# A change to a kernel

A Trainium2 kernel in raw Bass for eight cores. Each change is traced through the code before it is run; then its result is given, and at the end why.

## The inputs

The reference program's inputs, by name, type and shape, before any split over the cores:

~~~text
L0_attn_hidden_states: float32 [8, 1024, 128]
L0_attn_norm_w: float32 [128]
L0_attn_norm_b: float32 [128]
L0_attn_in_proj_w: float32 [512, 128]
L0_attn_conv_w: float32 [256, 1, 4]
L0_attn_conv_b: float32 [256]
L0_attn_x_proj_w: float32 [96, 256]
L0_attn_dt_proj_w: float32 [256, 64]
L0_attn_dt_proj_b: float32 [256]
L0_attn_A_log: float32 [256, 16]
L0_attn_D: float32 [256]
L0_attn_out_proj_w: float32 [128, 256]
L0_ffn_mix_kernel: float32 [3, 128]
L0_ffn_W1: float32 [9, 128, 32]
L0_ffn_b1: float32 [9, 32]
L0_ffn_W2: float32 [9, 32, 128]
L0_ffn_b2: float32 [9, 128]
L0_ffn_Wo1: float32 [128, 32]
L0_ffn_bo1: float32 [32]
L0_ffn_Wo2: float32 [32, 9]
L0_ffn_bo2: float32 [9]
L0_ffn_gamma: float32 [128]
L0_ffn_beta: float32 [128]
~~~

## The kernel

This version passes the check below. Parts that the changes do not touch are left out, as marked.

~~~python
import numpy as np
import concourse.bass as bass
from concourse import mybir
from contextlib import ExitStack
f32 = mybir.dt.float32
bf16 = mybir.dt.bfloat16
ALU = mybir.AluOpType
ACT = mybir.ActivationFunctionType
AX = mybir.AxisListType
CORES, SEQ, DM = 8, 1024, 128
DI, DS, DC, DR = 256, 16, 4, 64
PATHS, PW = 9, 32
P = 128
TILES = SEQ // P
BLK = DI // P
DW = 32
NP = P // DW
J = P // DW
NG = DS // NP
EPS = 1e-5
CH = [152, 248, 248, 248, 128]
NC = len(CH)
TM = max(CH)
START = [sum(CH[:c]) for c in range(NC + 1)]
W = BLK * NG
UNITS = NC * W
DVE_N = (0, 1)
ST_RING = 3
YC_RING = 4
SUM_LAG = 2
AHEAD = 2
TR_TILES = [(0, 2), (2, 4), (4, 6), (6, 7), (7, 8)]
OUT_TILES = [(0, 1), (1, 3), (3, 5), (5, 7), (7, 8)]
FFN_TILES = [None, (0, 2), (2, 4), (4, 6), (6, 8)]
FFNS = [c for c in range(NC) if FFN_TILES[c]]
HEAD = dict(ident=P, wxz=2 * DI, convb=BLK, normw=1, normb=1, alog=BLK * J * NG, dpar=BLK, mix=3, b1=3,
            wo2=PATHS, bo2=PATHS, desc=PATHS)
MID = dict(xpw=BLK * (DR + 2 * DS), dtw=DI, bsel=2 * P, ssum=DW)
TAIL = dict(wo=BLK * DM, w1=PATHS * PW + PW, w2=3 * DM, gamma=DM, beta=DM, pathsel=3 * P)
BEFORE = dict(TRANSPOSE=-12, PROJ_XA=-11, PROJ_XB=-10, SILU=-10, PROJ_DBL=-9, PROJ_DT=-8, SOFT=-7, POOL_SOFT=-6,
              PROJ_Z=-7, PROJ_B=-3)
PAST = dict(GATE0=-3, GATE1=1, OUT=2, STAT1=2, ROOT1=3, NORM1=3, X1T=4, X1B=4, MIX=5, HB=6, HA=7, HA_ACT=7,
            SCORES=7, CHOOSE=7, CHOICE=8, KEEP=9, DVE_KEEP=9, SECOND=10, STAT2=10, ROOT2=11, NORM2=11, ROOT3=12,
            NORM3=12)
LATE = 2
STEPS = UNITS + 14
BANK = dict(transpose=0, x=0, dbl=0, dt=0, z=0, out=1, x1t=1, mix=1, HB=1, HA=0, scores=1, choice=1, MA=0, MB=1, Y=0)
PROLOGUE = [("transpose", 0, 0), ("xa", 0, 0), ("xb", 0, 1), ("transpose", 1, 0), ("dbl", 0, 1), ("dt", 0, 1),
            ("x", 1, 0), ("z", 0, 1), ("z", 1, 0)]
def before(c, name):
    return W * c + BEFORE[name] + LATE * (c == 1 and name != "PROJ_B")
def past(c, name):
    return W * (c + 1) + PAST[name]
def bank_orders():
    order = [(i - 100, 0, 0, name, c, bank) for i, (name, c, bank) in enumerate(PROLOGUE)]
    done = [(name, c) for name, c, _ in PROLOGUE]
    for c in range(NC):
        jobs = [("dt", "PROJ_DT"), ("dbl", "PROJ_DBL"), ("x", "PROJ_XA"), ("z", "PROJ_Z"), ("transpose", "TRANSPOSE")]
# ... lines 59 to 68 left out
BANK_JOBS = bank_orders()
JOB_AT = {job: (b, i) for b, jobs in enumerate(BANK_JOBS) for i, job in enumerate(jobs)}
LN_GROUPS = [[(0, 2), (2, 4), (4, 8)], OUT_TILES, [t for t in FFN_TILES if t], [t for t in FFN_TILES if t]]
def unit(s):
    return s // W, s // NG % BLK, s % NG
def on_dve(s):
    return s % NG in DVE_N
def dve_made(s):
    return sum(on_dve(i) for i in range(s + 1))
def pool_made(s):
    return s + 1 - dve_made(s)
class Steps:
    def __init__(self, eng, sem):
        self.eng, self.sem, self.count = eng, sem, 0
    def did(self, ins):
        ins.then_inc(self.sem, 1)
        self.count += 1
    def wait(self):
        self.eng.wait_ge(self.sem, self.count)
def build(nc, x_in, head_in, convw_in, mid_in, tail_in, out):
    x_tok = x_in.rearrange("(n p) m -> p n m", p=P)
    out_tok = out.rearrange("(n p) m -> p n m", p=P)
    dt_dram = [nc.dram_tensor(f"dt_rows{c}", [DW, J * BLK * CH[c]], f32, kind="Internal").ap() for c in range(NC)]
    du_dram = [nc.dram_tensor(f"du_rows{c}", [DW, J * BLK * CH[c]], f32, kind="Internal").ap() for c in range(NC)]
    bc_dram = [nc.dram_tensor(f"bc_rows{c}", [NP, 2 * NG * CH[c]], f32, kind="Internal").ap() for c in range(NC)]
    with ExitStack() as ctx:
        def sb(name, shape, dt=f32):
            return ctx.enter_context(nc.sbuf_tensor(name, shape, dt))
        def ps(name, shape, dt=f32):
            return ctx.enter_context(nc.psum_tensor(name, shape, dt))
        def sem(name):
            return ctx.enter_context(nc.semaphore(name))
# ... lines 101 to 103 left out
        def part(tile, widths, name):
            names = list(widths)
            start = sum(widths[n] for n in names[:names.index(name)])
            return tile[:, start:start + widths[name]]
# ... lines 108 to 115 left out
        convr = sb("convr", [1, DC * DI])
        wcx = sb("wcx", [P, DC, DI])
# ... lines 118 to 122 left out
        ones = sb("ones", [1, P])
# ... lines 124 to 131 left out
        zs = sb("zs", [P, BLK, SEQ])
# ... lines 133 to 160 left out
        dec = [ps(f"dec{i}", [P, 1024]) for i in range(2)]
        by_bank = ps("by_bank", [P, 1024])
# ... lines 163 to 165 left out
        head_loaded = sem("head_loaded")
        convr_loaded = sem("convr_loaded")
        mid_loaded = sem("mid_loaded")
        tail_loaded = sem("tail_loaded")
        pads_ready = sem("pads_ready")
# ... lines 171 to 174 left out
        conv_full = sem("conv_full")
# ... lines 176 to 188 left out
        bc_loaded = [sem(f"bc_loaded{c}") for c in range(NC)]
        dt_loaded = [sem(f"dt_loaded{c}") for c in range(NC)]
        du_loaded = [sem(f"du_loaded{c}") for c in range(NC)]
        rep_full = sem("rep_full")
        rep_copied = sem("rep_copied")
        b_full = sem("b_full")
        u_ready = sem("u_ready")
        z_ready = sem("z_ready")
# ... lines 197 to 203 left out
        dve_prod = sem("dve_prod")
# ... lines 205 to 219 left out
        block = ctx.enter_context(nc.Block())
        def tok(c):
            return slice(START[c], START[c + 1])
        def full(name, c):
            b, i = JOB_AT[name, c]
            return bank_full[b], i + 1
        def freed(name, c):
            b, i = JOB_AT[name, c]
            return bank_free[b], i + 1
        def bank_of(name, c):
            return banks[JOB_AT[name, c][0]]
        def free_sem(name, c):
            return bank_free[JOB_AT[name, c][0]]
        def full_sem(name, c):
            return bank_full[JOB_AT[name, c][0]]
        def x_jobs(c):
            return [("xa", c), ("xb", c)] if c == 0 else [("x", c)]
        def packed(tile, c):
            return tile[:, 0:BLK * CH[c]].rearrange("p (k t) -> p k t", k=BLK)
        def replicas(tile, c):
            return tile[:, c % 2, 0:J * BLK * CH[c]].rearrange("p (j k t) -> p j k t", j=J, k=BLK)
        def bc_of(c):
            return bc_rep[:, c % 2, 0:2 * NG * CH[c]].rearrange("p (w n t) -> p w n t", w=2, n=NG)
        def segments(s):
            t = CH[s // W]
            return st[:, s % (ST_RING * NG), 0:J * (1 + t)].rearrange("p (j t) -> p j t", j=J)
        def decays_of(s):
            t = CH[s // W]
            return dec[s % 2][:, 0:J * (1 + t)].rearrange("p (j t) -> p j t", j=J)
        def products_of(s):
            t = CH[s // W]
            return yc[:, s % YC_RING, 0:J * t].rearrange("p (j t) -> p j t", j=J)
        def y_of(c):
            return y_bank[:, 0:CH[c]]
        def halves(bank, t):
            return bank[:, 0:BLK * t].rearrange("p (k t) -> p k t", k=BLK)
        def first_rep(bank):
            return bank[:, :].rearrange("p (j t) -> p j t", j=J)[:, :, 0:CH[0]]
        @block.sync
        def _(sp):
            sp.dma_start(xt[:, 0:2, :], x_tok[:, 0:2, :]).then_inc(x_loaded[0], 16)
            sp.dma_start(convr[:, :], convw_in.unsqueeze(0).rearrange("o i d -> o (i d)")).then_inc(convr_loaded, 16)
            sp.dma_start(head[:, :], head_in).then_inc(head_loaded, 16)
            sp.dma_start(xt[:, 2:4, :], x_tok[:, 2:4, :]).then_inc(x_loaded[1], 16)
            sp.dma_start(mid[:, :], mid_in).then_inc(mid_loaded, 16)
            sp.dma_start(xt[:, 4:, :], x_tok[:, 4:, :]).then_inc(x_loaded[2], 16)
            sp.dma_start(tail[:, :], tail_in).then_inc(tail_loaded, 16)
            def store_bc(c):
                sp.wait_ge(*freed("dbl", c))
                sp.dma_start(bc_dram[c].rearrange("n (w t) -> (n w) t", w=2 * NG),
                             xd[DR:DR + 2 * DS, c % 2, 0:CH[c]]).then_inc(bc_stored, 16)
            def replicate_bc(c):
                sp.wait_ge(bc_stored, 16 * (c + 1))
                if c >= 2:
                    sp.wait_ge(pool_prod, pool_made(W * (c - 1) - 1))
                    sp.wait_ge(cmul_done, W * (c - 1))
                sp.dma_start(bc_rep[:, c % 2, 0:2 * NG * CH[c]],
                             bc_dram[c].unsqueeze(1).broadcast_to([NP, DW, 2 * NG * CH[c]])
                             ).then_inc(bc_loaded[c], 16)
            def store_dt(c):
                sp.wait_ge(dt_ready, c + 1)
                sp.dma_start(dt_dram[c].rearrange("d (j q) -> (d j) q", j=J), dtv[:, 0:BLK * CH[c]]).then_inc(dt_stored, 16)
            def store_du(c):
                sp.wait_ge(du_ready, c + 1)
                sp.dma_start(du_dram[c].rearrange("d (j q) -> (d j) q", j=J), duv[:, 0:BLK * CH[c]]).then_inc(du_stored, 16)
            def spread(tile, dram, c, loaded):
                if c > 0:
                    sp.dma_start(tile[:, c % 2, 0:J * BLK * CH[c]],
                                 dram[c].unsqueeze(0).broadcast_to([NP, DW, J * BLK * CH[c]])).then_inc(loaded[c], 16)
                    return
                for n in range(NP):
                    sp.dma_start(replicas(tile, c)[DW * n:DW * (n + 1), :, 1, :],
                                 dram[c].rearrange("d (j k t) -> d j k t", j=J, k=BLK)[:, :, 1, :]
                                 ).then_inc(loaded[c], 16)
            def replicate_dt(c):
                sp.wait_ge(dt_stored, 16 * (c + 1))
                if c >= 2:
                    sp.wait_ge(decay_done, W * (c - 1))
                spread(dt_rep, dt_dram, c, dt_loaded)
            def replicate_du(c):
                sp.wait_ge(du_stored, 16 * (c + 1))
                if c >= 2:
                    sp.wait_ge(dve_prod, dve_made(W * (c - 1) - 1))
                    sp.wait_ge(pool_prod, pool_made(W * (c - 1) - 1))
                spread(du_rep, du_dram, c, du_loaded)
            def store(c):
                a, b = FFN_TILES[c]
                sp.wait_ge(out_ready, FFNS.index(c) + 1)
                sp.dma_start(out_tok[:, a:b, :], y_out[:, a:b, :]).then_inc(out_stored, 16)
# ... lines 309 to 325 left out
        def _(pe):
            mm = nc.tensor.matmul
            def take(name, c):
                b, i = JOB_AT[name, c]
                if i > 0:
                    pe.wait_ge(bank_free[b], i)
                return banks[b]
            def transpose_tokens(c):
                pe.wait_ge(hn_ready, min(c, 2) + 1)
                bank = take("transpose", c)
                a, b = TR_TILES[c]
                for i, t in enumerate(range(a, b)):
                    last = nc.tensor.transpose(bank[:, i * P:(i + 1) * P], hn[:, t, :], ident[:, :])
                last.then_inc(full_sem("transpose", c), 1)
            def convolve(c, k, cols):
                for i in range(DC):
                    last = mm(cols, wcx[:, i, k * P:(k + 1) * P], ht[:, START[c] + i:START[c + 1] + i],
                              start=i == 0, stop=i == DC - 1)
                return last
            def project_first_x(k):
                name = ("xa", "xb")[k]
                bank = take(name, 0)
                pe.wait_ge(*freed("transpose", 0))
                pe.wait_ge(wcx_ready, k + 1)
                pe.wait_ge(pads_ready, 1)
                convolve(0, k, bank[:, 0:CH[0]]).then_inc(full_sem(name, 0), 1)
            def project_xa(c):
                bank = halves(take("x", c), CH[c])
                pe.wait_ge(*freed("transpose", c))
                convolve(c, 0, bank[:, 0, :])
            def project_xb(c):
                bank = halves(bank_of("x", c), CH[c])
                convolve(c, 1, bank[:, 1, :]).then_inc(full_sem("x", c), 1)
            def project_z(c):
                bank = halves(take("z", c), CH[c])
                for k in range(BLK):
                    last = mm(bank[:, k, :], wxz[:, DI + k * P:DI + (k + 1) * P],
                              ht[:, DC - 1 + START[c]:DC - 1 + START[c + 1]], start=True, stop=True)
                last.then_inc(full_sem("z", c), 1)
            def project_dbl(c):
                if c == 0:
                    pe.wait_ge(mid_loaded, 16)
                bank = take("dbl", c)
                for job in x_jobs(c):
                    pe.wait_ge(*freed(*job))
                for k in range(BLK):
                    last = mm(bank[0:DR + 2 * DS, 0:CH[c]], xpw[:, k, :], u[:, k, tok(c)],
                              start=k == 0, stop=k == BLK - 1)
                last.then_inc(full_sem("dbl", c), 1)
            def project_dt(c):
                bank = halves(take("dt", c), CH[c])
                pe.wait_ge(*freed("dbl", c))
                rows = DR + 2 * DS + 1
                for k in range(BLK):
                    last = mm(bank[:, k, :], dtw[0:rows, k * P:(k + 1) * P], xd[0:rows, c % 2, 0:CH[c]],
                              start=True, stop=True)
                last.then_inc(full_sem("dt", c), 1)
            def replicate_first(tile, bank):
                for j in range(J):
                    last = mm(first_rep(bank)[:, j, :], selrep[:, j, :, :].rearrange("p n d -> p (n d)"),
                              packed(tile, 0)[:, 0, :], start=True, stop=True)
                last.then_inc(rep_full, 1)
            def project_b(c):
                pe.wait_ge(*freed("dbl", c))
                if c == 0:
                    pe.wait_ge(rep_copied, 2)
                else:
                    pe.wait_ge(dve_prod, dve_made(W * c - 1))
                for i in range(len(DVE_N)):
                    last = mm(b_bank[:, i * CH[c]:(i + 1) * CH[c]], bsel[DR:DR + 2 * DS, i, :],
                              xd[DR:DR + 2 * DS, c % 2, 0:CH[c]], start=True, stop=True)
                last.then_inc(b_full, 1)
            def sum_states(s):
                c, k, n = unit(s)
                y = y_of(c)
                if n == 0:
                    if s == 0:
                        pe.wait_ge(diag_ready, 1)
                    else:
                        pe.wait_ge(gate_done, s // NG)
                    mm(y, diag_d[:, k, :], u[:, k, tok(c)], start=True, stop=False)
                pe.wait_ge(cmul_done, s + 1)
                for j in range(J):
                    last = mm(y_bank[DW * j:DW * j + DW, 0:CH[c]], ssum[:, :], products_of(s)[:, j, :],
                              start=False, stop=n == NG - 1)
                last.then_inc(ysum_done, 1)
            def project_out(c):
# ... lines 413 to 415 left out
                a, b = OUT_TILES[c]
                pe.wait_ge(x_loaded[0 if b <= 2 else 1 if b <= 4 else 2], 16)
                pe.wait_ge(gate_done, BLK * (c + 1))
                for i, t in enumerate(range(a, b)):
# ... lines 420 to 424 left out
            def transpose_x1(c):
                bank = take("x1t", c)
                pe.wait_ge(*freed("out", c))
                a, b = OUT_TILES[c]
                for i, t in enumerate(range(a, b)):
                    last = nc.tensor.transpose(bank[:, i * P:(i + 1) * P], x1[:, t, :], ident[:, :])
                last.then_inc(full_sem("x1t", c), 1)
            def mix_tokens(c):
                bank = take("mix", c)
                pe.wait_ge(*freed("x1t", c))
                if c == FFNS[0]:
                    pe.wait_ge(mix_ready, 1)
                a = FFN_TILES[c][0] * P
                for i in range(3):
                    last = mm(bank[:, 0:2 * P], diag_mix[:, i, :], x1t[:, a + i:a + i + 2 * P],
                              start=i == 0, stop=i == 2)
                last.then_inc(full_sem("mix", c), 1)
            def hidden_last(c):
                bank = take("HB", c)
                pe.wait_ge(*freed("mix", c))
                mm(bank[0:2 * PW, 0:2 * P], w1[:, 2 * P:2 * P + 2 * PW], xm[:, :], start=True, stop=True
                   ).then_inc(full_sem("HB", c), 1)
            def hidden(c):
                bank = halves(take("HA", c), 2 * P)
                pe.wait_ge(*freed("mix", c))
                for k in range(2):
                    last = mm(bank[:, k, :], w1[:, k * P:(k + 1) * P], xm[:, :], start=True, stop=True)
                last.then_inc(full_sem("HA", c), 1)
            def scores(c):
                bank = take("scores", c)
                pe.wait_ge(*freed("HB", c))
                for i in range(2):
                    last = mm(bank[:, i * PATHS:(i + 1) * PATHS], tanh_t[PW:2 * PW, i * P:(i + 1) * P],
                              wo2[PW:2 * PW, :], start=True, stop=True)
                last.then_inc(full_sem("scores", c), 1)
            def choice(c):
                bank = take("choice", c)
                pe.wait_ge(*freed("scores", c))
                for i in range(2):
                    last = mm(bank[PW:PW + PATHS, i * P:(i + 1) * P], hot[:, i, :], ident[:, :], start=True, stop=True)
                last.then_inc(full_sem("choice", c), 1)
            def masks(c):
                bank = halves(take("MA", c), 2 * P)
                pe.wait_ge(choice_copied, FFNS.index(c) + 1)
                if c == FFNS[0]:
                    pe.wait_ge(pathsel_ready, 1)
                for k in range(2):
                    last = mm(bank[:, k, :], pathsel[PW:PW + PATHS, k, :], oh_t[PW:PW + PATHS, :],
                              start=True, stop=True)
                last.then_inc(full_sem("MA", c), 1)
                bank = take("MB", c)
                mm(bank[0:PW, 0:2 * P], pathsel[PW:PW + PATHS, 2, 0:PW], oh_t[PW:PW + PATHS, :],
                   start=True, stop=True).then_inc(full_sem("MB", c), 1)
            def second(c):
                bank = take("Y", c)
                pe.wait_ge(*freed("MA", c))
                pe.wait_ge(*freed("MB", c))
                a, b = FFN_TILES[c]
                for i, t in enumerate(range(a, b)):
                    cols, span = bank[:, i * DM:(i + 1) * DM], slice(i * P, (i + 1) * P)
                    mm(cols, ident[:, :], x1[:, t, :], start=True, stop=False)
                    for k in range(2):
                        mm(cols, hid[:, k, span], w2[:, k, :], start=False, stop=False)
                    last = mm(cols, hid8[0:PW + PATHS, span], w2[0:PW + PATHS, 2, :], start=False, stop=True)
                last.then_inc(full_sem("Y", c), 1)
            pe.wait_ge(warm_ready, 1)
            for _ in range(2):
                mm(y_bank, warm[:, 0:P], warm, start=True, stop=True)
            pe.wait_ge(ones_ready, 1)
            pe.wait_ge(convr_loaded, 16)
            for i in range(2):
                last = mm(dec[0][:, 512 * i:512 * (i + 1)], ones[:, :], convr[:, 512 * i:512 * (i + 1)],
                          start=True, stop=True)
            last.then_inc(conv_full, 1)
            pe.wait_ge(head_loaded, 16)
            transpose_tokens(0)
            project_first_x(0)
            project_first_x(1)
            transpose_tokens(1)
            project_dbl(0)
            project_dt(0)
            project_xa(1)
            pe.wait_ge(selrep_ready, 1)
            pe.wait_ge(dt_ready, 1)
            replicate_first(dtv, dec[1])
            pe.wait_ge(du_ready, 1)
            replicate_first(duv, by_bank)
            project_b(0)
            project_xb(1)
            project_z(0)
            project_z(1)
            for s in range(STEPS):
                if 0 <= s - SUM_LAG < UNITS:
                    sum_states(s - SUM_LAG)
                for c in range(1, NC):
                    if s == before(c, "PROJ_B"):
                        project_b(c)
                for c in range(NC):
                    if c in FFNS:
                        if s == past(c, "KEEP"):
# ... lines 525 to 544 left out
                for c in range(1, NC):
                    if s == before(c, "PROJ_DBL"):
                        project_dbl(c)
                for c in range(2, NC):
                    if s == before(c, "PROJ_XA"):
                        project_xa(c)
                for c in range(2, NC):
                    if s == before(c, "PROJ_XB"):
                        project_xb(c)
                for c in range(2, NC):
                    if s == before(c, "PROJ_Z"):
                        project_z(c)
                for c in range(2, NC):
                    if s == before(c, "TRANSPOSE"):
                        transpose_tokens(c)
        @block.scalar
        def _(act):
            table = nc.scalar.preload_act_table_set
            activate = nc.scalar.activation
            steps = Steps(act, act_step)
            def copy_transposed(c):
                act.wait_ge(*full("transpose", c))
                a, b = TR_TILES[c]
                activate(ht[:, DC - 1 + P * a:DC - 1 + P * b], bank_of("transpose", c)[:, 0:P * (b - a)], ACT.Identity,
                         scale=normw[:, 0:1], bias=normb[:, 0:1]).then_inc(free_sem("transpose", c), 1)
            def silu_first_x(k):
                name = ("xa", "xb")[k]
                act.wait_ge(*full(name, 0))
                activate(u[:, k, tok(0)], bank_of(name, 0)[:, 0:CH[0]], ACT.Silu, bias=convb[:, k:k + 1]
                         ).then_inc(free_sem(name, 0), 1)
            def silu_x(c):
                act.wait_ge(*full("x", c))
                bank = halves(bank_of("x", c), CH[c])
                for k in range(BLK):
                    last = activate(u[:, k, tok(c)], bank[:, k, :], ACT.Silu, bias=convb[:, k:k + 1])
                last.then_inc(free_sem("x", c), 1)
            def copy_z(c):
                act.wait_ge(*full("z", c))
                activate(zs[:, :, tok(c)], halves(bank_of("z", c), CH[c]), ACT.Copy).then_inc(free_sem("z", c), 1)
            def silu_z(c):
                act.wait_ge(*freed("z", c))
                activate(zs[:, :, tok(c)], zs[:, :, tok(c)], ACT.Silu).then_inc(z_ready, 1)
            def copy_dbl(c):
                act.wait_ge(*full("dbl", c))
                if c >= 2:
                    act.wait_ge(bc_stored, 16 * (c - 1))
                    act.wait_ge(b_full, c - 1)
                activate(xd[0:DR + 2 * DS, c % 2, 0:CH[c]], bank_of("dbl", c)[0:DR + 2 * DS, 0:CH[c]], ACT.Copy
                         ).then_inc(free_sem("dbl", c), 1)
            def softplus_parts(c):
                act.wait_ge(*full("dt", c))
                if c >= 1:
                    act.wait_ge(dt_stored, 16 * c)
                    act.wait_ge(du_ready, c)
                bank = halves(bank_of("dt", c), CH[c])
                steps.did(activate(sp_y[:, :, 0:CH[c]], bank, ACT.Abs))
                steps.wait()
                activate(sp_y[:, :, 0:CH[c]], sp_y[:, :, 0:CH[c]], ACT.Exp, scale=-1.0).then_inc(sp_exp, 1)
                act.wait_ge(sp_exp, c + 1)
                activate(sp_ln[:, :, 0:CH[c]], sp_y[:, :, 0:CH[c]], ACT.Ln, bias=1.0).then_inc(sp_log, 1)
                activate(packed(dtv, c), bank, ACT.Relu).then_inc(free_sem("dt", c), 1)
            def copy_first(tile, bank, i):
                act.wait_ge(rep_full, i + 1)
                activate(replicas(tile, 0)[:, :, 0, :], first_rep(bank), ACT.Copy).then_inc(rep_copied, 1)
            def decays(s):
                c, k, n = unit(s)
                if s == 0:
                    act.wait_ge(a_ready, 1)
                    act.wait_ge(consts_ready, 1)
                    act.wait_ge(rep_copied, 1)
                if s == (NG if c == 0 else W * c):
                    act.wait_ge(dt_loaded[c], 16 * (1 if c else NP))
                if s >= 2:
                    act.wait_ge(scan_done, s - 1)
                cols = decays_of(s)
                if s % W < 2 and (c == 0 or CH[c] != CH[c - 1]):
                    activate(cols[:, :, 0], zeros[:, :], ACT.Copy)
                for j in range(J):
                    last = activate(cols[:, j, 1:], replicas(dt_rep, c)[:, j, k, :], ACT.Exp,
                                    scale=a_cols[:, J * k + j, n:n + 1])
                last.then_inc(decay_done, 1)
            def inverse_root(i, group):
                a, b = group
                v = rs[i][:, 1, a:b]
                act.wait_ge(mv_ready[i], LN_GROUPS[i].index(group) + 1)
                steps.did(activate(v, mv[i][:, a:b, 1], ACT.Ln, bias=eps[:, 0:1]))
                steps.wait()
                activate(rs[i][:, 0, a:b], v, ACT.Exp, scale=-0.5).then_inc(rs_ready[i], 1)
            def copy_x1t(c):
                act.wait_ge(*full("x1t", c))
                a, b = OUT_TILES[c]
                activate(x1t[:, 1 + P * a:1 + P * b], bank_of("x1t", c)[:, 0:P * (b - a)], ACT.Copy
                         ).then_inc(free_sem("x1t", c), 1)
            def copy_mixed(c):
                act.wait_ge(*full("mix", c))
                activate(xm[:, :], bank_of("mix", c)[:, 0:2 * P], ACT.Copy).then_inc(free_sem("mix", c), 1)
            def copy_last_hidden(c):
                act.wait_ge(*full("HB", c))
                if c > FFNS[0]:
                    act.wait_ge(*full("Y", c - 1))
                bank = bank_of("HB", c)
                activate(hid8[0:PW, :], bank[0:PW, 0:2 * P], ACT.Identity, bias=b1[0:PW, 2:3])
                activate(tanh_t[PW:2 * PW, :], bank[PW:2 * PW, 0:2 * P], ACT.Tanh, bias=b1[PW:2 * PW, 2:3]
                         ).then_inc(free_sem("HB", c), 1)
            def copy_hidden(c):
                act.wait_ge(*full("HA", c))
                if c > FFNS[0]:
                    act.wait_ge(*full("Y", c - 1))
                bank = halves(bank_of("HA", c), 2 * P)
                for k in range(2):
                    last = activate(hid[:, k, :], bank[:, k, :], ACT.Identity, bias=b1[:, k:k + 1])
                last.then_inc(free_sem("HA", c), 1)
            def copy_choice(c):
                act.wait_ge(*full("choice", c))
                rows = slice(PW, PW + PATHS)
                activate(oh_t[rows, :], bank_of("choice", c)[rows, 0:2 * P], ACT.Copy).then_inc(choice_copied, 1)
                activate(hid8[rows, :], bank_of("choice", c)[rows, 0:2 * P], ACT.Copy
                         ).then_inc(free_sem("choice", c), 1)
            windows = sorted({before(c, "SILU") for c in range(1, NC)} | {past(c, "HB") for c in FFNS})
            def z_window(c):
                if c < 2:
                    return before(1, "SILU")
                return min(w for w in windows if w > before(c, "PROJ_Z"))
            def silus(s):
                if s not in windows:
                    return
                table("silu_and_others")
                for c in FFNS:
                    if s == past(c, "HB"):
                        copy_last_hidden(c)
                for c in range(1, NC):
                    if s == before(c, "SILU"):
                        silu_x(c)
                for c in range(NC):
                    if s == z_window(c):
                        if c < 2:
                            copy_z(c)
                        silu_z(c)
                table("natural_log_exp_and_others")
            table("silu_and_others")
            act.wait_ge(head_loaded, 16)
            copy_transposed(0)
            silu_first_x(0)
            silu_first_x(1)
            copy_transposed(1)
            table("natural_log_exp_and_others")
            act.wait_ge(consts_ready, 1)
            activate(ln_one[:, :], zeros[:, 0:1], ACT.Ln, bias=1.0).then_inc(ln_one_ready, 1)
            activate(a_neg[:, :], a_neg[:, :], ACT.Exp).then_inc(a_exp, 1)
            copy_dbl(0)
            softplus_parts(0)
            copy_first(dt_rep, dec[1], 0)
            decays(0)
            copy_first(du_rep, by_bank, 1)
            for s in range(STEPS):
                if s + 1 < UNITS:
                    decays(s + 1)
                for c in range(NC):
                    if c in FFNS:
                        if s == past(c, "ROOT3"):
# ... lines 705 to 714 left out
                        copy_x1t(c)
                    if s == past(c, "ROOT1"):
                        inverse_root(1, OUT_TILES[c])
                silus(s)
                for c in range(1, NC):
                    if s == before(c, "PROJ_DT"):
                        softplus_parts(c)
                    if s == before(c, "PROJ_DBL"):
                        copy_dbl(c)
                    if c > 1 and s == before(c, "PROJ_Z"):
                        copy_z(c)
                    if c > 1 and s == before(c, "TRANSPOSE"):
                        copy_transposed(c)
        @block.gpsimd
        def _(pool):
            tt, ts = nc.gpsimd.tensor_tensor, nc.gpsimd.tensor_scalar
            steps = Steps(pool, pool_step)
            def inverse_root(i, group):
                a, b = group
                v = rs[i][:, 1, a:b]
                pool.wait_ge(mv_ready[i], LN_GROUPS[i].index(group) + 1)
                steps.did(ts(v, mv[i][:, a:b, 1], EPS, None, ALU.add))
                steps.wait()
                tt(rs[i][:, 0, a:b], v, neg_half[:, a:b], ALU.pow).then_inc(rs_ready[i], 1)
            def product_with_b(s):
                c, k, n = unit(s)
                first = min(i for i in range(NG) if not on_dve(i))
                if s % W == first:
                    pool.wait_ge(bc_loaded[c], 16)
                if s == first:
                    pool.wait_ge(rep_copied, 2)
                if s == (NG if c == 0 else W * c) + first:
                    pool.wait_ge(du_loaded[c], 16 * (1 if c else NP))
                if s >= ST_RING * NG:
                    pool.wait_ge(cmul_done, s - ST_RING * NG + 1)
                    pool.wait_ge(h_saved, s // NG - ST_RING + 1)
                tt(segments(s)[:, :, 1:], replicas(du_rep, c)[:, :, k, :],
                   bc_of(c)[:, 0, n, :].unsqueeze(1).broadcast_to([P, J, CH[c]]), ALU.mult
                   ).then_inc(pool_prod, 1)
            def save_states(s):
                c, k, n = unit(s)
                a, b = s // NG * NG % (ST_RING * NG), (s // NG + BLK) * NG % (ST_RING * NG)
                t, t2 = CH[c], CH[c + 1]
                pool.wait_ge(scan_done, s + 1)
                old = st[:, a:a + NG, 0:J * (1 + t)].rearrange("p n (j t) -> p n j t", j=J)
                new = st[:, b:b + NG, 0:J * (1 + t2)].rearrange("p n (j t) -> p n j t", j=J)
                nc.gpsimd.tensor_copy(new[:, :, :, 0], old[:, :, :, t]).then_inc(h_saved, 1)
            def times_c(s):
                c, k, n = unit(s)
                pool.wait_ge(scan_done, s + 1)
                if s % W == 0:
                    pool.wait_ge(bc_loaded[c], 16)
                if s >= YC_RING:
                    pool.wait_ge(ysum_done, s - YC_RING + 1)
                tt(products_of(s), segments(s)[:, :, 1:], bc_of(c)[:, 1, n, :].unsqueeze(1).broadcast_to([P, J, CH[c]]),
                   ALU.mult).then_inc(cmul_done, 1)
            def softplus_sum(c):
                dt, du = packed(dtv, c), packed(duv, c)
                pool.wait_ge(sp_small, c)
                pool.wait_ge(*freed("dt", c))
                tt(dt, dt, sp_t[:, :, 0:CH[c]], ALU.add).then_inc(dt_ready, 1)
                pool.wait_ge(dt_ready, c + 1)
                pool.wait_ge(du_stored, 16 * c)
                tt(du, dt, u[:, :, tok(c)], ALU.mult).then_inc(du_ready, 1)
            steps.did(nc.gpsimd.memset(neg_half[:, :], -0.5))
            nc.gpsimd.memset(zeros[:, :], 0.0)
            nc.gpsimd.memset(eps[:, :], EPS).then_inc(consts_ready, 1)
            steps.wait()
            inverse_root(0, LN_GROUPS[0][0])
            pool.wait_ge(head_loaded, 16)
            inverse_root(0, LN_GROUPS[0][1])
            by_row = ident.rearrange("p (d j) -> p j d", j=J)
            for j in range(J):
                last = nc.gpsimd.tensor_copy(selrep[:, j, :, :], by_row[:, j:j + 1, :].broadcast_to([P, NP, DW]))
            last.then_inc(selrep_ready, 1)
            for k in range(BLK):
                last = ts(diag_d[:, k, :].rearrange("p (j d) -> p j d", j=J), by_row, dpar[:, k:k + 1], None, ALU.mult)
            last.then_inc(diag_ready, 1)
# ... lines 793 to 803 left out
            for s in range(STEPS):
# ... lines 805 to 813 left out
                for c in range(NC):
                    if s == past(c, "X1B"):
                        a, b = OUT_TILES[c]
                        pool.wait_ge(*freed("out", c))
                        tt(x1b[:, a:b, :], x1[:, a:b, :], beta[:, :].unsqueeze(1).broadcast_to([P, b - a, DM]),
                           ALU.add).then_inc(x1b_ready, 1)
        @block.vector
        def _(dve):
            tt, ts, stt = nc.vector.tensor_tensor, nc.vector.tensor_scalar, nc.vector.scalar_tensor_tensor
            steps = Steps(dve, dve_step)
            def statistics(i, group, src):
                a, b = group
                for t in range(a, b):
                    last = nc.vector.bn_stats(bn[i][:, t, :], src(t))
                steps.did(last)
                steps.wait()
                for t in range(a, b):
                    last = nc.vector.bn_aggr(mv[i][:, t, :], bn[i][:, t, :])
                last.then_inc(mv_ready[i], 1)
            def root_ready(i, group):
                dve.wait_ge(rs_ready[i], LN_GROUPS[i].index(group) + 1)
            def normalise(i, t, dst, src):
                return ts(dst, src, mv[i][:, t, 0:1], rs[i][:, 0, t:t + 1], ALU.subtract, ALU.mult)
# ... lines 837 to 850 left out
            def softplus_first():
                dt, du = packed(dtv, 0), packed(duv, 0)
                steps.did(softplus_small(0))
                dve.wait_ge(*freed("dt", 0))
                steps.wait()
                tt(dt, dt, sp_t[:, :, 0:CH[0]], ALU.add).then_inc(dt_ready, 1)
                dve.wait_ge(dt_ready, 1)
                tt(du, dt, u[:, :, tok(0)], ALU.mult).then_inc(du_ready, 1)
            def product_with_b(s):
                c, k, n = unit(s)
                if s % W == 0:
                    dve.wait_ge(b_full, c + 1)
                if s == (NG if c == 0 else W * c):
                    dve.wait_ge(du_loaded[c], 16 * (1 if c else NP))
                if s >= ST_RING * NG:
                    dve.wait_ge(cmul_done, s - ST_RING * NG + 1)
                    dve.wait_ge(h_saved, s // NG - ST_RING + 1)
                i = DVE_N.index(n)
                tt(segments(s)[:, :, 1:], replicas(du_rep, c)[:, :, k, :],
                   b_bank[:, i * CH[c]:(i + 1) * CH[c]].unsqueeze(1).broadcast_to([P, J, CH[c]]), ALU.mult
                   ).then_inc(dve_prod, 1)
            def scan(s):
                c, k, n = unit(s)
                if s == 0:
                    dve.wait_ge(pads_ready, 1)
                if on_dve(s):
                    dve.wait_ge(dve_prod, dve_made(s))
                else:
                    dve.wait_ge(pool_prod, pool_made(s))
                if c > 0:
                    dve.wait_ge(h_saved, s // NG - BLK + 1)
                dve.wait_ge(decay_done, s + 1)
                size = J * (1 + CH[c])
                states = st[:, s % (ST_RING * NG), 0:size]
                nc.vector.tensor_tensor_scan(states, dec[s % 2][:, 0:size], states, 0.0, ALU.mult, ALU.add
                                             ).then_inc(scan_done, 1)
            def gate(c, k):
                dve.wait_ge(ysum_done, W * c + NG * (k + 1))
                dve.wait_ge(z_ready, c + 1)
                tt(g[:, k, tok(c)], y_of(c), zs[:, k, tok(c)], ALU.mult).then_inc(gate_done, 1)
            def out_source(c):
                a, b = OUT_TILES[c]
                bank = bank_of("out", c)
                return lambda t: bank[:, (t - a) * DM:(t - a + 1) * DM]
            def norm1_statistics(c):
                dve.wait_ge(*full("out", c))
                statistics(1, OUT_TILES[c], out_source(c))
            def norm1(c):
                root_ready(1, OUT_TILES[c])
                src = out_source(c)
                for t in range(*OUT_TILES[c]):
                    last = normalise(1, t, x1[:, t, :], src(t))
                last.then_inc(free_sem("out", c), 1)
            def choose(c):
                bank = bank_of("scores", c)
                wide = [P, 2, PATHS]
                raw, v, e = (bank[:, i:i + 2 * PATHS].rearrange("p (t n) -> p t n", t=2) for i in (0, 64, 128))
                top, first = (score_max[m][:, :] for m in range(2))
                dve.wait_ge(*full("scores", c))
                steps.did(tt(v, raw, bo2[:, :].unsqueeze(1).broadcast_to(wide), ALU.add))
                steps.wait()
# ... lines 912 to 919 left out
                tt(hot[:, :, :], e, first.unsqueeze(2).broadcast_to(wide), ALU.is_equal
                   ).then_inc(free_sem("scores", c), 1)
            def keep_chosen(c):
                dve.wait_ge(*full("MA", c))
                dve.wait_ge(*freed("HA", c))
                tt(hid[:, :, :], hid[:, :, :], halves(bank_of("MA", c), 2 * P), ALU.mult).then_inc(free_sem("MA", c), 1)
                dve.wait_ge(*full("MB", c))
                dve.wait_ge(*freed("HB", c))
                tt(hid8[0:PW, :], hid8[0:PW, :], bank_of("MB", c)[0:PW, 0:2 * P], ALU.mult
                   ).then_inc(free_sem("MB", c), 1)
            def second_source(c):
                a, b = FFN_TILES[c]
                bank = bank_of("Y", c)
                return lambda t: bank[:, (t - a) * DM:(t - a + 1) * DM]
            def norm2_statistics(c):
                dve.wait_ge(*full("Y", c))
                statistics(2, FFN_TILES[c], second_source(c))
            def norm2(c):
# ... lines 938 to 946 left out
                for t in range(a, b):
                    last = stt(s_[:, t, :], src(t), rs[2][:, 0, t:t + 1], x1b[:, t, :], ALU.mult, ALU.add)
                last.then_inc(free_sem("Y", c), 1)
                dve.wait_ge(*freed("Y", c))
                statistics(3, FFN_TILES[c], lambda t: s_[:, t, :])
            def norm3(c):
                root_ready(3, FFN_TILES[c])
                for t in range(*FFN_TILES[c]):
                    last = normalise(3, t, y_out[:, t, :], s_[:, t, :])
                last.then_inc(out_ready, 1)
# ... lines 957 to 962 left out
            for s in range(W):
                last = nc.vector.memset(segments(s)[:, :, 0], 0.0)
            last.then_inc(pads_ready, 1)
            def norm0_statistics(i):
                dve.wait_ge(x_loaded[i], 16)
                statistics(0, LN_GROUPS[0][i], lambda t: xt[:, t, :])
            def norm0(i):
                root_ready(0, LN_GROUPS[0][i])
                for t in range(*LN_GROUPS[0][i]):
                    last = normalise(0, t, hn[:, t, :], xt[:, t, :])
                last.then_inc(hn_ready, 1)
            norm0_statistics(0)
            norm0(0)
            dve.wait_ge(head_loaded, 16)
            dve.wait_ge(conv_full, 1)
            for k in range(BLK):
                cols = slice(k * P, (k + 1) * P)
                tt(wcx[:, :, cols], dec[0][:, :].rearrange("p (i d) -> p i d", i=DC)[:, :, cols],
                   wxz[:, cols].unsqueeze(1).broadcast_to([P, DC, P]), ALU.mult).then_inc(wcx_ready, 1)
            norm0_statistics(1)
            norm0(1)
            dve.wait_ge(a_exp, 1)
            ts(a_neg[:, :], a_neg[:, :], -1.0, None, ALU.mult).then_inc(a_ready, 1)
            softplus_first()
            norm0_statistics(2)
            dve.wait_ge(rep_copied, 2)
            product_with_b(0)
            for s in range(STEPS):
                if s + 1 < UNITS and on_dve(s + 1):
                    product_with_b(s + 1)
                if s < UNITS:
                    scan(s)
                if s == 0:
                    norm0(2)
                for c in range(NC):
# ... lines 998 to 1019 left out
def kernel(**inputs):
# ... lines 1021 to 1024 left out
    A = {k.replace("L0_", ""): _np.ascontiguousarray(v) for k, v in inputs.items()}
    F = _np.float32
    def blocks(v):
        return v.reshape((-1, 128) + v.shape[1:]).swapaxes(0, 1)
    def pack(*parts):
        return _np.ascontiguousarray(_np.concatenate([_np.asarray(v).reshape(128, -1) for v in parts], axis=1))
    def padded(rows, start, v):
        full = _np.zeros((rows,) + v.shape[1:], F)
        full[start:start + len(v)] = v
        return full
# ... lines 1035 to 1037 left out
    ch = _np.arange(256).reshape(2, 4, 32).transpose(0, 2, 1).reshape(256)
# ... lines 1039 to 1052 left out
    head = pack(
        _np.eye(128, dtype=F), win.T, blocks(A["attn_conv_b"][ch]), A["attn_norm_w"], A["attn_norm_b"],
        A["attn_A_log"].reshape(8, 32, 4, 4).transpose(3, 1, 0, 2), blocks(A["attn_D"][ch]),
        A["ffn_mix_kernel"].T, blocks(b1), padded(128, 32, A["ffn_Wo2"]), _np.broadcast_to(A["ffn_bo2"], (128, 9)),
        _np.broadcast_to(_np.arange(9, 0, -1).astype(F), (128, 9)))
    dtw = padded(128, 0, A["attn_dt_proj_w"][ch].T) + padded(128, 96, A["attn_dt_proj_b"][ch][None, :])
    mid = pack(xpw, dtw, bsel, ssum)
    tail = pack(blocks(A["attn_out_proj_w"].T), w1, blocks(w2), _np.broadcast_to(A["ffn_gamma"], (128, 128)),
                _np.broadcast_to(A["ffn_beta"], (128, 128)), pathsel)
    convw = _np.ascontiguousarray(A["attn_conv_w"][ch, 0, :].T)
    x = A["attn_hidden_states"]
    feeds = [dict(in_x=_np.ascontiguousarray(x[i]), in_head=head, in_convw=convw, in_mid=mid, in_tail=tail)
             for i in range(8)]
    nc = _bacc.Bacc("TRN2", target_bir_lowering=False, num_devices=8)
    args = [nc.dram_tensor(name, a.shape, _mybir.dt.float32, kind="ExternalInput").ap() for name, a in feeds[0].items()]
    args.append(nc.dram_tensor("out_y", (1024, 128), _mybir.dt.float32, kind="ExternalOutput").ap())
    build(nc, *args)
    r = _run(nc, feeds, core_ids=list(range(8)))
    return _np.stack([r.results[i]["out_y"] for i in range(8)])
~~~

## The check

Each version is built for the chip and then run in the instruction-level simulator with its race detector on. The run must end, and the outputs must be finite and agree with the reference within bounds. A version can fail by a data race, a semaphore race, a deadlock, NaN or inf, wrong values, a read of memory that it has not written, or a refusal by the build. The simulator fills memory that was never written with NaN and refuses most reads of bytes that still belong to an earlier tile. The race detector takes semaphore waits and drains, with what follows from them, as order. Queue order serves between TensorE's matmuls and transposes, except in the row-tile case below; on another engine it does not order a compute instruction's write after an earlier compute instruction's read, whatever the distance. It also counts as data races, when nothing orders them, two engines on one PSUM bank and 32-partition quadrant, reads included; two matmuls from different row tiles of one tiling mode into one bank and quadrant; and two Pool instructions in which different Q7 cores both read or both write the same 16 partitions, the cores being counted from each operand's start partition. A wait on an engine's compute instruction covers its earlier compute instructions. Most reads of SBUF or PSUM bytes last written under another tensor's name are refused, padding included.

## Change 1, to the kernel above

~~~diff
--- before.py
+++ after.py
@@ -45,8 +45,8 @@
 LATE = 2
 STEPS = UNITS + 14
 BANK = dict(transpose=0, x=0, dbl=0, dt=0, z=0, out=1, x1t=1, mix=1, HB=1, HA=0, scores=1, choice=1, MA=0, MB=1, Y=0)
-PROLOGUE = [("transpose", 0, 0), ("xa", 0, 0), ("xb", 0, 1), ("transpose", 1, 0), ("dbl", 0, 1), ("dt", 0, 1),
-            ("x", 1, 0), ("z", 0, 1), ("z", 1, 0)]
+PROLOGUE = [("transpose", 0, 0), ("xa", 0, 0), ("xb", 0, 1), ("dbl", 0, 0), ("z", 0, 1), ("transpose", 1, 1),
+            ("dt", 0, 0), ("x", 1, 1)]
 def before(c, name):
     return W * c + BEFORE[name] + LATE * (c == 1 and name != "PROJ_B")
 def past(c, name):
@@ -258,7 +258,7 @@
         @block.sync
         def _(sp):
             sp.dma_start(xt[:, 0:2, :], x_tok[:, 0:2, :]).then_inc(x_loaded[0], 16)
-            sp.dma_start(convr[:, :], convw_in.unsqueeze(0).rearrange("o i d -> o (i d)")).then_inc(convr_loaded, 16)
+            sp.dma_start(convr[:, :], convw_in.unsqueeze(0)).then_inc(convr_loaded, 16)
             sp.dma_start(head[:, :], head_in).then_inc(head_loaded, 16)
             sp.dma_start(xt[:, 2:4, :], x_tok[:, 2:4, :]).then_inc(x_loaded[1], 16)
             sp.dma_start(mid[:, :], mid_in).then_inc(mid_loaded, 16)
@@ -380,6 +380,9 @@
                     last = mm(bank[:, k, :], dtw[0:rows, k * P:(k + 1) * P], xd[0:rows, c % 2, 0:CH[c]],
                               start=True, stop=True)
                 last.then_inc(full_sem("dt", c), 1)
+            def spread_taps(k):
+                half = slice(DC * P * k, DC * P * (k + 1))
+                mm(dec[0][:, half], ones[:, :], convr[:, half], start=True, stop=True).then_inc(conv_full, 1)
             def replicate_first(tile, bank):
                 for j in range(J):
                     last = mm(first_rep(bank)[:, j, :], selrep[:, j, :, :].rearrange("p n d -> p (n d)"),
@@ -389,6 +392,7 @@
                 pe.wait_ge(*freed("dbl", c))
                 if c == 0:
                     pe.wait_ge(rep_copied, 2)
+                    pe.wait_ge(dve_prod, len(DVE_N))
                 else:
                     pe.wait_ge(dve_prod, dve_made(W * c - 1))
                 for i in range(len(DVE_N)):
@@ -492,16 +496,15 @@
                 mm(y_bank, warm[:, 0:P], warm, start=True, stop=True)
             pe.wait_ge(ones_ready, 1)
             pe.wait_ge(convr_loaded, 16)
-            for i in range(2):
-                last = mm(dec[0][:, 512 * i:512 * (i + 1)], ones[:, :], convr[:, 512 * i:512 * (i + 1)],
-                          start=True, stop=True)
-            last.then_inc(conv_full, 1)
+            spread_taps(0)
             pe.wait_ge(head_loaded, 16)
             transpose_tokens(0)
+            spread_taps(1)
             project_first_x(0)
             project_first_x(1)
+            project_dbl(0)
+            project_z(0)
             transpose_tokens(1)
-            project_dbl(0)
             project_dt(0)
             project_xa(1)
             pe.wait_ge(selrep_ready, 1)
@@ -509,10 +512,8 @@
             replicate_first(dtv, dec[1])
             pe.wait_ge(du_ready, 1)
             replicate_first(duv, by_bank)
+            project_xb(1)
             project_b(0)
-            project_xb(1)
-            project_z(0)
-            project_z(1)
             for s in range(STEPS):
                 if 0 <= s - SUM_LAG < UNITS:
                     sum_states(s - SUM_LAG)
@@ -551,7 +552,7 @@
                 for c in range(2, NC):
                     if s == before(c, "PROJ_XB"):
                         project_xb(c)
-                for c in range(2, NC):
+                for c in range(1, NC):
                     if s == before(c, "PROJ_Z"):
                         project_z(c)
                 for c in range(2, NC):
@@ -662,8 +663,6 @@
                          ).then_inc(free_sem("choice", c), 1)
             windows = sorted({before(c, "SILU") for c in range(1, NC)} | {past(c, "HB") for c in FFNS})
             def z_window(c):
-                if c < 2:
-                    return before(1, "SILU")
                 return min(w for w in windows if w > before(c, "PROJ_Z"))
             def silus(s):
                 if s not in windows:
@@ -675,23 +674,25 @@
                 for c in range(1, NC):
                     if s == before(c, "SILU"):
                         silu_x(c)
-                for c in range(NC):
+                for c in range(1, NC):
                     if s == z_window(c):
-                        if c < 2:
-                            copy_z(c)
                         silu_z(c)
                 table("natural_log_exp_and_others")
-            table("silu_and_others")
-            act.wait_ge(head_loaded, 16)
-            copy_transposed(0)
-            silu_first_x(0)
-            silu_first_x(1)
-            copy_transposed(1)
             table("natural_log_exp_and_others")
             act.wait_ge(consts_ready, 1)
             activate(ln_one[:, :], zeros[:, 0:1], ACT.Ln, bias=1.0).then_inc(ln_one_ready, 1)
+            inverse_root(0, LN_GROUPS[0][0])
+            act.wait_ge(head_loaded, 16)
             activate(a_neg[:, :], a_neg[:, :], ACT.Exp).then_inc(a_exp, 1)
+            copy_transposed(0)
+            table("silu_and_others")
+            silu_first_x(0)
+            silu_first_x(1)
+            act.wait_ge(*full("z", 0))
+            activate(zs[:, :, tok(0)], halves(bank_of("z", 0), CH[0]), ACT.Silu).then_inc(free_sem("z", 0), 1)
+            table("natural_log_exp_and_others")
             copy_dbl(0)
+            copy_transposed(1)
             softplus_parts(0)
             copy_first(dt_rep, dec[1], 0)
             decays(0)
@@ -721,7 +722,7 @@
                         softplus_parts(c)
                     if s == before(c, "PROJ_DBL"):
                         copy_dbl(c)
-                    if c > 1 and s == before(c, "PROJ_Z"):
+                    if s == before(c, "PROJ_Z"):
                         copy_z(c)
                     if c > 1 and s == before(c, "TRANSPOSE"):
                         copy_transposed(c)
@@ -780,7 +781,6 @@
             nc.gpsimd.memset(zeros[:, :], 0.0)
             nc.gpsimd.memset(eps[:, :], EPS).then_inc(consts_ready, 1)
             steps.wait()
-            inverse_root(0, LN_GROUPS[0][0])
             pool.wait_ge(head_loaded, 16)
             inverse_root(0, LN_GROUPS[0][1])
             by_row = ident.rearrange("p (d j) -> p j d", j=J)
@@ -858,7 +858,15 @@
                 tt(du, dt, u[:, :, tok(0)], ALU.mult).then_inc(du_ready, 1)
             def product_with_b(s):
                 c, k, n = unit(s)
-                if s % W == 0:
+                if s == 0:
+                    dve.wait_ge(pads_ready, 1)
+                    dve.wait_ge(rep_full, 2)
+                    dve.wait_ge(bc_loaded[0], 16)
+                if s < NG:
+                    tt(segments(s)[:, :, 1:], first_rep(by_bank),
+                       bc_of(0)[:, 0, n, :].unsqueeze(1).broadcast_to([P, J, CH[0]]), ALU.mult).then_inc(dve_prod, 1)
+                    return
+                if s == (NG if c == 0 else W * c):
                     dve.wait_ge(b_full, c + 1)
                 if s == (NG if c == 0 else W * c):
                     dve.wait_ge(du_loaded[c], 16 * (1 if c else NP))
@@ -886,7 +894,9 @@
                                              ).then_inc(scan_done, 1)
             def gate(c, k):
                 dve.wait_ge(ysum_done, W * c + NG * (k + 1))
-                dve.wait_ge(z_ready, c + 1)
+                dve.wait_ge(*freed("z", c))
+                if c > 0:
+                    dve.wait_ge(z_ready, c)
                 tt(g[:, k, tok(c)], y_of(c), zs[:, k, tok(c)], ALU.mult).then_inc(gate_done, 1)
             def out_source(c):
                 a, b = OUT_TILES[c]
@@ -974,10 +984,10 @@
             norm0_statistics(0)
             norm0(0)
             dve.wait_ge(head_loaded, 16)
-            dve.wait_ge(conv_full, 1)
             for k in range(BLK):
                 cols = slice(k * P, (k + 1) * P)
-                tt(wcx[:, :, cols], dec[0][:, :].rearrange("p (i d) -> p i d", i=DC)[:, :, cols],
+                dve.wait_ge(conv_full, k + 1)
+                tt(wcx[:, :, cols], dec[0][:, :].rearrange("p (k i d) -> p k i d", k=BLK, i=DC)[:, k, :, :],
                    wxz[:, cols].unsqueeze(1).broadcast_to([P, DC, P]), ALU.mult).then_inc(wcx_ready, 1)
             norm0_statistics(1)
             norm0(1)
@@ -985,7 +995,6 @@
             ts(a_neg[:, :], a_neg[:, :], -1.0, None, ALU.mult).then_inc(a_ready, 1)
             softplus_first()
             norm0_statistics(2)
-            dve.wait_ge(rep_copied, 2)
             product_with_b(0)
             for s in range(STEPS):
                 if s + 1 < UNITS and on_dve(s + 1):
@@ -1059,7 +1068,7 @@
     mid = pack(xpw, dtw, bsel, ssum)
     tail = pack(blocks(A["attn_out_proj_w"].T), w1, blocks(w2), _np.broadcast_to(A["ffn_gamma"], (128, 128)),
                 _np.broadcast_to(A["ffn_beta"], (128, 128)), pathsel)
-    convw = _np.ascontiguousarray(A["attn_conv_w"][ch, 0, :].T)
+    convw = _np.ascontiguousarray(A["attn_conv_w"][ch, 0, :].reshape(2, 128, 4).swapaxes(1, 2)).reshape(1024)
     x = A["attn_hidden_states"]
     feeds = [dict(in_x=_np.ascontiguousarray(x[i]), in_head=head, in_convw=convw, in_mid=mid, in_tail=tail)
              for i in range(8)]
~~~

### Trace

1. Hunks in order.
 - `PROLOGUE`: banks[0] now gets transpose0, xa0, dbl0, dt0. banks[1] gets xb0, z0, transpose1, x1. ("z",1) leaves the prologue.
 - SP: `convw_in.unsqueeze(0)` on a flat input.
 - PE: `spread_taps(k)` into `dec[0]`, one `conv_full` increment each.
 - PE `project_b(0)`: extra wait `dve_prod` >= 2, issued after `project_xb(1)`.
 - PE start-up: dbl0, z0, transpose1, dt0. z1 moves into the loop.
 - ACT: z0 is read from PSUM by Silu; `inverse_root(0, LN_GROUPS[0][0])` comes to ACT; `copy_transposed(1)` after `copy_dbl(0)`; `z_window` and `copy_z` for c=1.
 - Pool: its first `inverse_root` is gone.
 - DVE: products with s < 4 read `by_bank` directly; gate waits; `wcx` indexing; `dve.wait_ge(rep_copied, 2)` removed.
 - Host: convw laid out as (k, i, d).

2. Tap layout. The host gives [256,4] -> (2,128,4) -> (2,4,128) -> 1024, order (k i d). `half` is 0:512, then 512:1024, because DC*P = 512. The DVE reads `"p (k i d) -> p k i d"`[:, k], shape [P,4,128], against `wxz` broadcast to the same shape. The DMA is [1,1024] to [1,1024]. Values match.

3. Can `spread_taps(1)` collide with the DVE read of tap half 0? `dec[0]` is 4096 bytes per partition, two 2 KiB banks. Half 0 fills one and half 1 the other. `dve.wait_ge(conv_full, k + 1)` orders each read after its own matmul. Different banks, so no conflict. `decays(0)` overwrites `dec[0]` only after `a_ready`, which the DVE increments after both `wcx` products and which covers them.

4. Bank jobs, run by hand. PE takes: transpose0 (bank 0, i=0), xa0 (bank 0, i=1), xb0 (bank 1, i=0), dbl0 (bank 0, i=2, waits free 2), z0 (bank 1, i=1), transpose1 (bank 1, i=2, waits z0 freed), dt0 (bank 0, i=3), x1 (bank 1, i=3). ACT frees transpose0, xa0, xb0, z0, dbl0, transpose1, dt0. Per bank the orders agree. z0 reads `ht` columns 3:155, written by `copy_transposed(0)`, whose completion PE already awaited. `copy_transposed(1)` writes columns from 259 on, disjoint from those.

5. Is there a start-up cycle? ACT waits `mv_ready[0]` >= 1, from the DVE's first statistics. The DVE then waits `rs_ready[0]` >= 1 from ACT. PE transposes after `hn_ready` 1, then issues `spread_taps(1)`, which the DVE needs for k=1. The DVE continues to `norm0(1)`, giving `hn_ready` 2 for transpose1. ACT reaches softplus afterwards. No cycle is found.

6. `rs_ready[0]` now has two incrementing engines. Pool's second-group increment waits for `mv_ready[0]` >= 2, issued by the DVE only after `norm0(0)` passed `rs_ready[0]` >= 1. Thus only ACT can meet the first wait, and Pool's increment is ordered after it. `eps` and `zeros` are covered by ACT's `consts_ready` wait. `neg_half` is still awaited through Pool's `steps.wait()`.

7. z1: `before(1, "PROJ_Z")` = 8-7+2 = 3. PE, and ACT's `copy_z(1)`, act at s=3; `z_window(1)` is at or before `before(2, "SILU")` = 6. `z_ready` counts from c=1, so `z_ready >= c` fits, and c=0 is closed by `freed("z", 0)`. The ordering inside `bank_orders` is left out and is not judged.

8. First products. NG = 4, so on the DVE the new branch serves s=0 and s=1. It waits for `pads_ready` 1, `rep_full` 2 and `bc_loaded[0]` 16. Then `tt(segments(s)[:, :, 1:], first_rep(by_bank), ...)` reads `by_bank`. `first_rep` takes four groups at columns 0, 256, 512 and 768, each 152 wide: both banks, all 128 partitions. It has one PSUM tensor input, with `bc_of(0)` in SBUF, so it is legal. The written data are the PE's du replicas, awaited by `rep_full` 2.

9. Who else touches `by_bank` then? ACT runs `copy_first(dt_rep, dec[1], 0)`, `decays(0)`, then `copy_first(du_rep, by_bank, 1)`. The last waits only for `rep_full` >= 2 and reads exactly the same `first_rep(by_bank)`. This is an ACT read and a DVE read of the same two banks and all four quadrants. The Trainium skill's PSUM page states that ScalarE-read with VectorE-read on one bank and quadrant raises the collision, identical bytes included.

10. Does any edge order them?
 - ACT before DVE would need a DVE wait on `rep_copied` 2 or a later ACT event. The old `dve.wait_ge(rep_copied, 2)` was that wait and is deleted. `bc_loaded[0]` leads back only to `freed("dbl", 0)`, an ACT event before the copy. `norm0_statistics(2)` waits for `x_loaded[2]` and its own steps. `product_with_b(1)` comes before `scan(0)`, and even that scan waits, of ACT's events, only for `decay_done` 1, which precedes the du copy.
 - DVE before ACT would need ACT to wait on `dve_prod` or `scan_done`. `decays(0)` has `s >= 2` false, so no scan wait, and `copy_first` has none.
 The two reads remain unordered in both directions. Queue order does not reach across engines.

11. Remaining: `project_b(0)` now waits for `rep_copied` 2 and `dve_prod` 2, so PE's later writes to this memory follow both readers. Products 0 and 1 need nothing from `project_b`, so that wait ends. Product 4 (s == NG) waits for `b_full` 1 and then for `du_loaded[0]` 64, which is consistent. Pool's first product keeps `rep_copied` 2. Overwriting `bc_rep` for c=2 waits for `cmul_done` 8, which follows scans 0 and 1 and hence the DVE products.

12. Weighing. The layout, bank jobs, counts and start-up waits hold as far as printed. One fault stands: `copy_first(du_rep, by_bank, 1)` on ACT and `product_with_b(0)` / `(1)` on the DVE read the same PSUM banks and quadrants with no ordering wait. The detector counts reads against reads, so the forecast is a data race on `by_bank`, met before any output.

Verdict before the run: it fails with a data race (chance of passing: 4 in 100).

### Result

The version failed with a data race.

~~~text
PsumBankConflict: PSUM bank conflict (core 0): DVE READ(by_bank) and the earlier Activation READ(by_bank) both use PSUM bank 4, partitions 0-31, and nothing orders them: the earlier instruction is Activation instruction #21 and engine DVE is only synchronized with Activation instructions through #14.
Prior Instruction I-794 : ACT Activation wait:S[rep_full]>=2 out=[dt.float32@du_rep_set:[[3968, 128], [304, 4], [1, 152]]] in=[dt.float32@by_bank_set:[[1024, 128], [256, 4], [1, 152]], 0, 1, 0] func=ActivationFunctionType.Copy  update:S[rep_copied]++1
Current Instruction I-1533 : DVE TensorTensor wait:S[bc_loaded0]>=16 out=[dt.float32@st_set+1:[[11952, 128], [153, 4], [1, 152]]] in=[dt.float32@by_bank_set:[[1024, 128], [256, 4], [1, 152]], dt.float32@bc_rep_set:[[3968, 128], [0, 4], [1, 152]]] op=AluOpType.mult  update:S[dve_prod]++1
~~~

## Trying a fix

Steps 9 and 10 found it: Activation I-794 is copy_first(du_rep, by_bank, 1), DVE I-1533 is product_with_b(0), both on bank 4. The DVE's order reaches Activation #14, not #21. Making ACT's copy wait for dve_prod 2 orders both products before it and keeps the removed DVE wait out.

~~~diff
--- before.py
+++ after.py
@@ -697,4 +697,5 @@
             copy_first(dt_rep, dec[1], 0)
             decays(0)
+            act.wait_ge(dve_prod, len(DVE_N))
             copy_first(du_rep, by_bank, 1)
             for s in range(STEPS):
~~~

ACT reads by_bank only after products 0 and 1. Those need pads_ready, rep_full 2 and bc_loaded[0], whose printed sources precede the copy; product 1 is issued before scan(0), so no cycle appears. Product 4 increments dve_prod in the same queue, after the counted ones. Pool and project_b(0) still get rep_copied 2. The remaining risk is the left-out SP order and the left-out lines of bank_orders, or a later fault that this one hid. Chance of passing: 85 in 100.

The patched version passed the check.

The pass confirms that `dve_prod` 2 before the du copy removes the conflict without a deadlock; the patched version was not run on a chip. The patch cures the fault. It gives up an early start of ScalarE's copy, and with it of Pool's first product, which now also follow both DVE products. The other place was `dve.wait_ge(rep_copied, 2)` on the DVE. The forecast's doubt about the SP order rests on left-out lines.

## Why change 1 failed

The deciding rule is the check's own: two engines on one PSUM bank and 32-partition quadrant need an order, reads included. Before the change the DVE's first products came after its `rep_copied` wait and read `b_bank`, which `project_b(0)` writes after the same wait. The Trainium skill's PSUM page measures ScalarE-read with VectorE-read as a collision with an error status and mostly wrong data. On a chip the fault would show whenever the two reads overlap in time.

The trace in hindsight. The forecast was right. Step 10 decided it by testing both directions for an edge, after step 9 had matched the regions; both hold. Step 11 rests on left-out lines where it says that `project_b`'s later writes to "this memory" follow both readers: the definition of `b_bank` is not printed. Step 4's bank numbers use the printed `PROLOGUE`, but `bank_orders` is partly left out. The pass of the patched version settles, for the simulator only, the doubts closed in steps 3, 5, 6 and 7, since all those changes remain in it.

To carry over. When a consumer is moved from an SBUF copy to the PSUM source of that copy, check that the copying engine and the new reader are ordered by a wait in one direction, because two reads of one bank and quadrant by different engines also collide.
